# A change to a kernel

A Trainium2 kernel in raw Bass. Each change is traced through the code before it is run; then its result is given, and at the end why.

## The inputs

The reference program's inputs, by name, type and shape:

~~~text
x: float32 [4, 256, 256]
ctx_2048: float32 [4, 256, 256]
mask_Bx1xS2_ff0: float32 [4, 1, 256]
mask_1xSxS2_ff0: float32 [1, 256, 256]
g_xattn: float32 [4]
g_ffn: float32 [4]
L0_ffn_weight: float32 [256, 256]
L1_ffn_wg: float32 [32, 256]
L1_ffn_w1: float32 [32, 256, 96]
L1_ffn_v1: float32 [32, 256, 96]
L1_ffn_w2: float32 [32, 96, 256]
L2_xattn_Wq: float32 [256, 2048]
L2_xattn_bq: float32 [2048]
L2_xattn_Wk: float32 [256, 512]
L2_xattn_bk: float32 [512]
L2_xattn_Wv: float32 [256, 512]
L2_xattn_bv: float32 [512]
L2_xattn_Wo: float32 [2048, 256]
L2_xattn_qn_w: float32 [128]
L2_xattn_kn_w: float32 [128]
L2_ffn_router_logits: float32 [256, 8]
L2_ffn_gating_einsum: float32 [8, 2, 256, 256]
L2_ffn_linear: float32 [8, 256, 256]
L2_ffn_per_expert_scale: float32 [8]
L2_ffn_router_scale: float32 [256]
L3_xattn_ln_w: float32 [256]
L3_xattn_ln_b: float32 [256]
L3_xattn_wq: float32 [2048, 256]
L3_xattn_wq_scale: float32 []
L3_xattn_q_in_scale: float32 [256]
L3_xattn_wqx: float32 [2048, 256]
L3_xattn_wqx_scale: float32 []
L3_xattn_qx_in_scale: float32 [256]
L3_xattn_wk: float32 [1024, 256]
L3_xattn_wk_scale: float32 []
L3_xattn_k_in_scale: float32 [256]
L3_xattn_wv: float32 [1024, 256]
L3_xattn_wv_scale: float32 []
L3_xattn_v_in_scale: float32 [256]
L3_xattn_w_kv_x: float32 [2048, 256]
L3_xattn_qln_w: float32 [128]
L3_xattn_qln_b: float32 [128]
L3_xattn_kln_w: float32 [128]
L3_xattn_kln_b: float32 [128]
L3_xattn_qxln_w: float32 [128]
L3_xattn_qxln_b: float32 [128]
L3_xattn_kxln_w: float32 [128]
L3_xattn_kxln_b: float32 [128]
L3_xattn_wproj: float32 [256, 4096]
L3_xattn_proj_w_scale: float32 []
L3_xattn_proj_in_scale: float32 []
L3_xattn_proj_smooth: float32 [4096]
L3_ffn_wa: float32 [256, 16]
L3_ffn_rg: float32 [16, 256, 128]
L3_ffn_rgb: float32 [16, 128]
L3_ffn_rw1: float32 [16, 256, 128]
L3_ffn_rb1: float32 [16, 128]
L3_ffn_rw2: float32 [16, 128, 256]
L3_ffn_rb2: float32 [16, 256]
L3_ffn_sg: float32 [2, 256, 128]
L3_ffn_sgb: float32 [2, 128]
L3_ffn_sw1: float32 [2, 256, 128]
L3_ffn_sb1: float32 [2, 128]
L3_ffn_sw2: float32 [2, 128, 256]
L3_ffn_sb2: float32 [2, 256]
~~~

## The kernel

This version passes the check below. Parts that the changes do not touch are left out, as marked.

~~~python
import numpy as np
import concourse.bass as bass
import concourse.mybir as mybir
from contextlib import ExitStack
F32 = mybir.dt.float32
BF16 = mybir.dt.bfloat16
I32 = mybir.dt.int32
F32R = mybir.dt.float32r
U32 = mybir.dt.uint32
U16 = mybir.dt.uint16
ALU = mybir.AluOpType
ACT = mybir.ActivationFunctionType
AX = mybir.AxisListType
P = 128
B, S, D = 4, 256, 256
NT = B * S // P
# ... lines 17 to 19 left out
HALF = 512
# ... lines 21 to 25 left out
HEADS = 16
# ... lines 27 to 32 left out
COL, _at = {}, 0
for _name, _n in COLS:
    COL[_name] = (_at, _at + _n)
    _at += _n
NCOL = _at
class Steps:
    def __init__(self, eng, sem):
        self.eng, self.sem, self.base, self.k = eng, sem, 0, 0
    def mark(self, ins):
        ins.then_inc(self.sem, 1)
        self.k += 1
    def wait(self):
        self.eng.wait_ge(self.sem, self.base + self.k)
    def enter(self, i, per):
        self.outer, self.per = self.base + self.k, per
        self.base, self.k = self.outer + i * per, 0
    def leave(self, trips):
        assert self.k == self.per, (self.sem, self.k, self.per)
        self.base, self.k = self.outer + self.per * trips, 0
class Ffn:
    def __init__(self, name, layer, experts, width, blocks, func, biased, before=(0, 0, 0)):
        self.name, self.layer, self.E, self.F, self.FB, self.func, self.biased = (
            name, layer, experts, width, blocks, func, biased)
# ... lines 56 to 124 left out
L2F = Ffn("l2f", 2, 8, 128, 2, ACT.Gelu_apprx_tanh, False)
# ... lines 126 to 154 left out
PARTS = ((0, 4), (4, 6), (6, 8))
# ... lines 156 to 158 left out
def build(nc, T, out, we_dram, kv_first, kv_cross, rows_in, rows_out):
    ctx = ExitStack()
    with ctx:
# ... lines 162 to 171 left out
        ones_col = sb("ones_col", [P, 1])
        cols = sb("cols", [P, NCOL])
# ... lines 174 to 191 left out
        we = sb("we", [P, NT, 32])
        wshapes = [("k", [P, KB, 1024]), ("v", [P, KB, 1024]), ("q", [P, KB, 2048]), ("o", [P, HEADS, D])]
        with ExitStack() as a:
            wsets = [{n: sb(f"w{n}{i}", shape, where=a) for n, shape in wshapes} for i in range(2)]
        with ExitStack() as a:
            wo_raw = sb("wo_raw", [P, HEADS, D], where=a)
# ... lines 198 to 207 left out
            before = sb("before", [P, P], where=a)
# ... lines 209 to 230 left out
        w_high, w_low = ({n: sb(f"w{n}_{part}", shape, F32R) for n, shape in wshapes} for part in ("high", "low"))
# ... lines 232 to 272 left out
        with ExitStack() as a:
# ... lines 274 to 288 left out
            w13_hi = [sb(f"w13_hi{i}", [P, KB * 2 * 256], F32R, where=a) for i in range(2)]
            w2_hi = [sb(f"w2_hi{i}", [P, 2, D], F32R, where=a) for i in range(2)]
            with ExitStack() as low:
                w13 = [sb(f"w13_{i}", [P, KB * 2 * 256], where=low) for i in range(2)]
                w2 = [sb(f"w2_{i}", [P, 2, D], where=low) for i in range(2)]
            w13_lo = [sb(f"w13_lo{i}", [P, KB * 2 * 256], F32R, where=a) for i in range(2)]
            w2_lo = [sb(f"w2_lo{i}", [P, 2, D], F32R, where=a) for i in range(2)]
            gated = [sb(f"gated_{i}", [P, HALF], where=a) for i in range(2)]
        with ExitStack() as a:
            sb("act_hold", [P, 2, NTOK], where=a)
            lg = sb("lg", [P, NT, 32], where=a)
            lgx = sb("lgx", [P, NT, 32], where=a)
            ex = sb("ex", [P, NT, 32], where=a)
            msk = sb("msk", [P, NT, 32], where=a)
# ... lines 303 to 388 left out
        dve_step, pool_step, act_step = sem("dve_step"), sem("pool_step"), sem("act_step")
# ... lines 390 to 406 left out
        layer_done = sem("layer_done")
        out_done = sem("out_done")
        logits_ready, logit_sub, exp_ready = sem("logits_ready"), sem("logit_sub"), sem("exp_ready")
        we_ready, we_turned, we_t_ready, bias_prod = (sem("we_ready"), sem("we_turned"),
# ... lines 411 to 425 left out
        lw = {k: sem(f"l3_{k}") for k in ("w_in", "w_mid", "w_hi", "w_lo", "wo_in", "wo_hi", "wo_lo")}
# ... lines 427 to 474 left out
        def _(sp):
# ... lines 476 to 487 left out
            def packed_first(c):
                n13 = KB * 2 * P
# ... lines 490 to 580 left out
            def packed_weights(f):
# ... lines 582 to 595 left out
                for c in range(chunks - 2):
                    sp.wait_ge(s["w13_split"], c + 1)
# ... lines 598 to 603 left out
            def values_load(b):
# ... lines 605 to 607 left out
                if b >= 2:
                    sp.wait_ge(s["o_ready"], (b - 1) * HEADS)
                cols_ = slice(b % 2 * HALF, (b % 2 + 1) * HALF)
                sp.dma_start(v_tok[:, :, cols_], kv_first[b, 1].rearrange("j p d -> p j d")).then_inc(s["values_in"], 16)
            def values_load_cross(b, n):
# ... lines 613 to 615 left out
                sp.wait_ge(s["o_ready"], (b - 1) * HEADS + 8 * n + 8)
                sp.dma_start(v_tok[:, :, n * HALF:(n + 1) * HALF], kv_cross[b - B, 1, n].rearrange("j p d -> p j d"))\
                    .then_inc(s["values_in"], 16)
            def cross_query(n):
                part = (slice(None), slice(None), slice(n * HALF, (n + 1) * HALF))
                sp.wait_ge(at["l3x"]["proj_ready"], L3X.projection(B - 1, "q", n))
                if n:
                    sp.wait_ge(lw["w_in"], 16 * (6 + n))
                sp.dma_start(wsets[1]["q"][part], T["l3c_q"][part]).then_inc(lw["w_in"], 16)
# ... lines 625 to 627 left out
            def shared_weights():
                s, n13 = fs["l3f"], KB * 2 * P
                sp.wait_ge(at["l3x"]["norm_ready"], len(L3X.normed))
                sp.wait_ge(zeroed, 16 * 4)
                for i in range(2):
                    sp.dma_start(last_w13[i][:, :], T["l3f_w"][ROUTED + i][:, 0:n13]).then_inc(s[f"w13_in{i}"], 16)
                    sp.dma_start(last_w2[i][:, 0, :], T["l3f_w"][ROUTED + i][:, n13:n13 + D])\
                        .then_inc(s[f"w2_in{i}"], 16)
            def routed_weights():
                sp.wait_ge(lw["wo_lo"], 5)
                for e in range(ROUTED):
                    if e == ROUTED - 1:
                        sp.wait_ge(at["l3x"]["pt_ready"], L3X.total)
                    sp.dma_start(tile_w[e][:, :], T["l3f_w"][e]).then_inc(lw["wo_in"], 16)
# ... lines 642 to 674 left out
            sp.wait_ge(layer_done, 4)
# ... lines 676 to 680 left out
            sp.dma_start(wsets[1]["k"][:, :, :], T["l3s_k"]).then_inc(lw["w_in"], 16)
# ... lines 682 to 693 left out
            for first in range(0, LISTS, 40):
                n = min(40, LISTS - first)
                sp.dma_start(rows_in[first:first + n].rearrange("n p d -> p n d"),
                             zero_rows[:, :].unsqueeze(1).to_broadcast([P, n, ROW])).then_inc(zeroed, 16)
# ... lines 698 to 700 left out
            sp.dma_start(wo_raw[:, :, :], T["l3c_o"]).then_inc(lw["wo_in"], 16)
# ... lines 702 to 716 left out
        def _(pool):
            st = Steps(pool, pool_step)
# ... lines 719 to 723 left out
            st.wait()
# ... lines 725 to 728 left out
            def part_scales(count):
                for _ in range(count):
                    here = slice(n_ln[0] % B * TB, (n_ln[0] % B + 1) * TB)
# ... lines 732 to 736 left out
            def root_mean_square():
# ... lines 738 to 740 left out
            def attention(f, fill=lambda t: None):
# ... lines 742 to 754 left out
                def last_difference(g):
# ... lines 756 to 758 left out
                    pool.tensor_tensor(o_e4[:, g % 8, :], of[:, g % 4, :], om[g // 4 % 2][:, g % 4, :],
                                       ALU.subtract).then_inc(s["o_all"], 1)
                for t in range(-8, f.end):
# ... lines 762 to 765 left out
                    if f.fp8:
                        for k in range(2):
                            for q in f.fours_at(t - f.out_lag + 1 - k):
                                if q >= f.total // 4 - ROUNDED_BY_VECTOR:
                                    continue
                                last_difference(4 * q + 2 * k)
# ... lines 772 to 778 stand in the diff
                raw13 = slice(n13, 2 * n13) if apart else slice(0, n13)
                raw2 = (slice(0, f.F), slice(1, 2) if apart else slice(0, f.FB))
                def first(i, slot):
# ... lines 782 to 792 stand in the diff
                        pool.wait_ge(s["y_ready"], (i * 2 + slot - 1) * 4)
                    part = (slice(0, f.F), slice(0, f.FB))
                    st.mark(pool.tensor_tensor(w2_hi[slot][part], w2[slot][raw2],
                                               ones_col[0:f.F, :].unsqueeze(2).to_broadcast([f.F, f.FB, D]), ALU.mult))
                    st.wait()
                    pool.tensor_tensor(w2_lo[slot][part], w2[slot][raw2], w2_hi[slot][part].bitcast(F32),
                                       ALU.subtract).then_inc(s["w2_split"], 1)
                def pair(i, ahead=True):
                    second(i, 0)
                    if ahead:
                        first(i + 1, 0)
                    second(i, 1)
                if apart:
                    first(1, 0)
                else:
                    first(0, 0)
# ... lines 809 to 826 stand in the diff
                if t == 57:
# ... lines 828 to 834 stand in the diff
                pool.wait_ge(s["w13_hi"], i + 1)
                pool.tensor_tensor(last_w13_lo[i % 2][:, :], last_w13[i % 2][:, :],
                                   last_w13_hi[i % 2][:, :].bitcast(F32), ALU.subtract).then_inc(s["w13_split"], 1)
            def last_low_second(i):
                s = fs["l3f"]
                pool.wait_ge(s["w2_hi"], i + 1)
                pool.tensor_tensor(last_w2_lo[i % 2][:, :, :], last_w2[i % 2][:, :, :],
                                   last_w2_hi[i % 2][:, :, :].bitcast(F32), ALU.subtract).then_inc(s["w2_split"], 1)
# ... lines 843 to 849 stand in the diff
                    last_low_first((t - 123) // 2)
                if t in (124, 126):
                    last_low_second((t - 124) // 2)
                if t == 0:
                    pool.wait_ge(layer_done, 6)
                    pool.memset(zero_rows[:, 0:D], 0.0).then_inc(const_ready, 1)
                    pool.memset(zero_rows[:, D:D + 1], PAD_ROW).then_inc(const_ready, 1)
                    pool.memset(zero_rows[:, D + 1:ROW], 0.0).then_inc(const_ready, 1)
                if t == 66:
# ... lines 859 to 864 left out
                    st.mark(pool.memset(before[:, :], 1.0))
                    st.wait()
# ... lines 867 to 890 left out
        def _(pe):
# ... lines 892 to 1046 left out
            def experts(f):
                s = fs[f.name]
                def first(e, slot, started=True):
                    pe.wait_ge(s["w13_split"], e + 1)
                    whi, wlo = (w[slot][:, 0:KB * 2 * f.F * f.FB].rearrange("p (k g f) -> p k g f", k=KB, g=2)
                                for w in (w13_hi, w13_lo))
                    n = 0
                    for fb in range(f.FB):
                        for half in range(2):
                            u = e * f.units + n
                            if not (isinstance(e, int) and u < 2):
                                pe.wait_ge(s["prod_done"], u - 1)
                            for g in range(2):
                                for kb in range(KB):
                                    for q, (w, h) in enumerate(((whi, h_hi), (whi, h_lo), (wlo, h_hi))):
                                        mm = pe.matmul(ps[2 * g + n % 2][0:f.F, :],
                                                       w[:, kb, g, fb * f.F:(fb + 1) * f.F],
                                                       h[:, kb, half * HALF:(half + 1) * HALF],
                                                       start=kb == 0 and q == 0, stop=kb == KB - 1 and q == 2)
                            mm.then_inc(s["gu_ready"], 1)
                            n += 1
                def second(e, slot):
                    pe.wait_ge(s["w2_split"], e + 1)
                    pe.wait_ge(s["act_ready"], (e + 1) * f.units)
                    for t in range(NT):
                        if t % 2 == 0 and not (isinstance(e, int) and e == 0):
                            pe.wait_ge(s["y_added"], e * 4 - 4 + t // 2 + 1)
                        for fb in range(f.FB):
                            for q, (a_, w) in enumerate(((act_hi, w2_hi), (act_hi, w2_lo), (act_lo, w2_hi))):
                                mm = pe.matmul(ps[4 + t // 2][:, (t % 2) * D:(t % 2 + 1) * D],
                                               a_[slot][0:f.F, fb, t * P:(t + 1) * P], w[slot][0:f.F, fb, :],
                                               start=fb == 0 and q == 0, stop=fb == f.FB - 1 and q == 2)
                        if t % 2:
                            mm.then_inc(s["y_ready"], 1)
                splits[0] += 4
                pe.wait_ge(h_split, splits[0])
                first(0, 0)
                first(1, 1)
                pe.wait_ge(we_ready, f.layer)
                second(0, 0)
                with pe.Fori(1, f.E // 2) as i:
                    first(i * 2, 0)
                    second(i * 2 - 1, 1)
                    first(i * 2 + 1, 1)
                    second(i * 2, 0)
                second(f.E - 1, 1)
            def packed_experts(f):
# ... lines 1094 to 1111 left out
                def down(i, k, last=False):
                    c, slot, half = parts(i, k)
                    first = isinstance(i, int) and 4 * i + k < 2
# ... lines 1115 to 1324 left out
            def near_logits(part, n):
                first, last = PARTS[part]
# ... lines 1327 to 1336 left out
            def ranks(part):
                first, last = PARTS[part]
# ... lines 1339 to 1403 left out
            def tile_down(j):
# ... lines 1405 to 1407 left out
                n13 = KB * 2 * P
# ... lines 1409 to 1440 left out
        def _(sc_eng):
            act_e = sc_eng
            st = Steps(act_e, act_step)
# ... lines 1444 to 1613 left out
            for c in range(2):
                s, n13 = fs["l1f"], KB * 2 * P
# ... lines 1616 to 1618 left out
                act_e.activation(w2_hi[c][:, 0:1, :], w2[c][:, 1:2, :], ACT.Copy).then_inc(first_hi, 1)
# ... lines 1620 to 1628 left out
            def router(E, func, n_in):
                act_e.wait_ge(logit_sub, n_in)
                act_e.activation(ex[:, :, 0:E], lgx[:, :, 0:E], func).then_inc(exp_ready, 1)
            def experts(f, beside):
                s = fs[f.name]
                def high(e, slot, n):
                    act_e.wait_ge(s["prod_done"], e * f.units + n + 1)
                    dst = act_hi[slot][0:f.F, n // 2, (n % 2) * HALF:(n % 2 + 1) * HALF]
                    act_e.activation(dst, gated[n % 2][0:f.F, :], ACT.Copy).then_inc(s["hi_ready"], 1)
                def one(e, slot):
                    for n in range(f.units):
                        u = e * f.units + n
                        act_e.wait_ge(s["gu_ready"], u + 1)
                        if not (isinstance(e, int) and u < 2):
                            act_e.wait_ge(s["act_ready"], u - 1)
                        extra = {}
                        if f.biased:
                            a = COL["gate_b"][0]
                            extra["bias"] = cols[:, bass.ds(e + a, 1)]
                            act_e.activation(waited[:, n % 2:n % 2 + 1], gate[:, 0:1], ACT.Copy)
                        act_e.activation(gated[n % 2][0:f.F, :], ps[n % 2][0:f.F, :], f.func,
                                         **extra).then_inc(s["gated_ready"], 1)
                        if n:
                            high(e, slot, n - 1)
                        if isinstance(e, int):
                            beside(u)
                    high(e, slot, f.units - 1)
                one(0, 0)
                one(1, 1)
                with act_e.Fori(1, f.E // 2) as i:
                    one(i * 2, 0)
                    one(i * 2 + 1, 1)
            def packed_experts(f):
                s = fs[f.name]
                def high(i, k):
                    act_e.wait_ge(s["prod_done"], i * 4 + k + 1)
                    half = k % 2
                    act_e.activation(act1_hi[k // 2 % 2][:, half * HALF:(half + 1) * HALF], gated[half][:, :],
                                     ACT.Copy).then_inc(s["hi_ready"], 1)
# ... lines 1668 to 1677 left out
                for half in range(2):
                    act_e.wait_ge(we_turned, half + 1)
                    act_e.activation(we_rows[:, half * HALF:(half + 1) * HALF], ps[6 + half][0:EXPERTS1, :],
                                     ACT.Copy).then_inc(we_t_ready, 1)
# ... lines 1682 to 1686 left out
            def attention(f, fill=lambda t: None):
# ... lines 1688 to 1704 left out
                def value(u):
# ... lines 1706 to 1708 left out
                    if b:
                        act_e.wait_ge(s["o_ready"], (b - 1) * HEADS + 8 * n + 8)
                    act_e.activation(v_tok[:, j, n * HALF:(n + 1) * HALF], ps[f.bank(p)][:, :],
                                     ACT.Copy).then_inc(s["v_out"], 1)
                def put(u):
                    b, what, j, n, r = f.unit(u)
                    act_e.wait_ge(s["turn_ready"], r + 1)
                    if what == "q":
                        feat, at_ = q_feat, 4 * n
                        if b:
                            act_e.wait_ge(s["s_ready"], (b - 1) * HEADS + 4 * n + 4)
                    elif f.biased:
                        feat, at_ = k_feat, b % 2 * 4
                        if b >= 2:
                            act_e.wait_ge(s["s_ready"], (b - 1) * HEADS)
                    else:
                        feat, at_ = k_feat, 4 * n
                        if b:
                            act_e.wait_ge(s["s_ready"], (b - 1) * HEADS + 8 * n + 8)
# ... lines 1728 to 1733 left out
                def exps(g):
# ... lines 1735 to 1741 left out
                    ins.then_inc(s["exp_ready"], 1)
                def probs_out(g):
# ... lines 1744 to 1746 left out
                    act_e.activation(probs_t[g % 2][:, :, :].rearrange("p a s -> p (a s)"), ps[4][:, :],
                                     ACT.Copy).then_inc(s["pt_out"], 1)
# ... lines 1749 to 1782 left out
            router(32, ACT.Exp, 1)
            packed_experts(L1F)
            late = begin_late(FIRST_LN, h_tok)
            def second_copy(b, bank):
                act_e.wait_ge(part_turned, SECOND_LN * B + b + 1)
                act_e.activation(part(h_feat, b), two(bank), ACT.Copy).then_inc(part_out, 1)
            def second_high(b, source):
                act_e.activation(part(h_hi, b), source, ACT.Copy).then_inc(h_hi_ready, 1)
            def high_self(t):
# ... lines 1792 to 1801 left out
                if 0 <= p < 8:
                    what, kb, here = HIGH_SELF[p]
                    if p == 0:
                        act_e.wait_ge(lw["w_in"], 96)
                        act_e.wait_ge(at[L2X.name]["proj_ready"], len(L2X.projected))
                        act_e.wait_ge(lw["w_mid"], len(MID_SELF))
                    i = COL[what + "_in"][0] + kb
                    act_e.activation(w_high[what][:, kb, here], wsets[1][what][:, kb, here], ACT.Copy,
                                     scale=in_scale[:, i:i + 1]).then_inc(lw["w_hi"], 1)
            run(attention(L2X, high_self))
# ... lines 1812 to 1828 stand in the diff
                if t in HIGH_CROSS_AT:
                    n, kb = divmod(HIGH_CROSS_AT.index(t), KB)
                    here = slice(n * HALF, (n + 1) * HALF)
                    act_e.wait_ge(lw["w_mid"], len(MID_SELF) + MID_CROSS.index((kb, n)) + 1)
                    act_e.activation(w_high["q"][:, kb, here], wsets[1]["q"][:, kb, here], ACT.Copy,
                                     scale=in_scale[:, 6 + kb:7 + kb]).then_inc(lw["w_hi"], 1)
                if t in OUT_CROSS_AT:
                    p = OUT_CROSS_AT.index(t)
                    act_e.wait_ge(at["l3x"]["out_ready"], (B - 1) * HEADS + 4 * p + 4)
                    if p == 0:
                        act_e.wait_ge(lw["wo_in"], 80)
                    part = slice(4 * p, 4 * p + 4)
                    act_e.activation(w_high["o"][:, part, :], wo_raw[:, part, :], ACT.Copy)\
                        .then_inc(lw["wo_hi"], 1)
            def copy_near(b, bank):
                act_e.wait_ge(part_turned, NEAR_LN * B + b + 1)
                act_e.activation(part(h_feat, b), two(bank), ACT.Copy).then_inc(part_out, 1)
                act_e.activation(part(near_hi[b // 2], b % 2), two(bank), ACT.Copy).then_inc(near_hi_ready, 1)
            def last_high_first(i):
# ... lines 1848 to 1851 left out
                act_e.activation(last_w13_hi[i % 2][:, :], last_w13[i % 2][:, :], ACT.Copy)\
                    .then_inc(s["w13_hi"], 1)
            def last_high_second(i):
# ... lines 1855 to 1858 left out
                act_e.activation(last_w2_hi[i % 2][:, :, :], last_w2[i % 2][:, :, :], ACT.Copy)\
                    .then_inc(s["w2_hi"], 1)
            def last_gelu(i):
                f, s, a = L3F, fs["l3f"], COL["gate_b"][0] + ROUTED + i % 2
# ... lines 1863 to 1865 left out
                act_e.activation(near_gated[i % 2][:, :], ps[i % 2][:, :], ACT.Gelu, bias=cols[:, a:a + 1])\
                    .then_inc(s["gated_ready"], 1)
            def last_high(i):
                f, s = L3F, fs["l3f"]
                act_e.wait_ge(s["prod_done"], f.u0 + i + 1)
                act_e.activation(last_act_hi[i][:, 0, :], near_gated[i % 2][:, :], ACT.Copy)\
                    .then_inc(s["hi_ready"], 1)
            def near_router(part):
                here = slice(*PARTS[part])
                act_e.wait_ge(logit_sub, part + 3)
                act_e.activation(near_ex[:, here, 0:16], near_lgx[:, here, 0:16], ACT.Exp, scale=-1.0)\
                    .then_inc(exp_ready, 1)
# ... lines 1878 to 1914 left out
            def tile_copy(j):
                act_e.wait_ge(turned, TN + j + 1)
                act_e.activation(tile_feat[j % 2][:, :, :].rearrange("p k t -> p (k t)"), ps[j % 2][:, 0:D],
                                 ACT.Copy).then_inc(turned_out, 1)
# ... lines 1919 to 1942 left out
        def _(v):
            st = Steps(v, dve_step)
            ss, rs = Steps(v, source_step_done), Steps(v, round_step_done)
            def link(ins):
                st.mark(ins)
                st.wait()
# ... lines 1949 to 2018 left out
            def context_scales():
# ... lines 2020 to 2026 left out
                v.sem_inc(c_scaled, 1)
# ... lines 2028 to 2041 left out
            def first_scales():
# ... lines 2043 to 2047 left out
                v.sem_inc(w0_by_vector, 1)
# ... lines 2049 to 2064 left out
            def first_low(c):
                s, n13 = fs["l1f"], KB * 2 * P
                v.wait_ge(first_hi, c + 1)
                v.tensor_tensor(w13_lo[c][:, 0:n13], w13[c][:, n13:2 * n13], w13_hi[c][:, 0:n13].bitcast(F32),
                                ALU.subtract).then_inc(s["w13_split"], 1)
                v.tensor_tensor(w2_lo[c][:, 0:1, :], w2[c][:, 1:2, :], w2_hi[c][:, 0:1, :].bitcast(F32),
                                ALU.subtract).then_inc(s["w2_split"], 1)
            def part_low(b):
# ... lines 2073 to 2075 left out
                v.tensor_tensor(h_lo[here], h_feat[here], h_hi[here].bitcast(F32), ALU.subtract).then_inc(h_split, 1)
# ... lines 2077 to 2086 left out
            v.tensor_copy(c_max_rows[:, :], c_max[:, :].to_broadcast([16, P])).then_inc(max_in, 1)
# ... lines 2088 to 2165 left out
            v.sem_inc(layer_done, 3)
# ... lines 2167 to 2169 left out
            def topk_weights(E, layer):
                shape = [P, NT, E]
                link(v.tensor_tensor(we[:, :, 0:E], ex[:, :, 0:E], msk[:, :, 0:E], ALU.mult))
                link(v.tensor_reduce(rsum[:, :], we[:, :, 0:E], AX.X, ALU.add))
                link(v.reciprocal(rrec[:, :], rsum[:, :]))
                link(v.tensor_scalar(rrec[:, :], rrec[:, :], gate[:, 4 + layer:5 + layer], None, ALU.mult))
                link(v.tensor_tensor(we[:, :, 0:E], we[:, :, 0:E], spread(rrec[:, :], shape), ALU.mult))
            def shifted(E):
                link(v.tensor_reduce(rsum[:, :], lg[:, :, 0:E], AX.X, ALU.max))
                v.tensor_tensor(lgx[:, :, 0:E], lg[:, :, 0:E], spread(rsum[:, :], [P, NT, E]),
                                ALU.subtract).then_inc(logit_sub, 1)
            def top2_mask(vals, E):
                for t in range(NT):
                    ins = v.max(out=top8[:, t, :], in_=vals[:, t, 0:E])
                link(ins)
                for t in range(NT):
                    ins = v.max_index(out=idx8[:, t, :], in_max=top8[:, t, :], in_values=vals[:, t, 0:E])
                link(ins)
# ... lines 2188 to 2209 stand in the diff
                        if f.biased:
                            ins = v.scalar_tensor_tensor(g, ps[2 + n % 2][0:f.F, :],
                                                         cols[:, bass.ds(e + COL["up_b"][0], 1)],
                                                         g, ALU.add, ALU.mult)
                        else:
                            ins = v.tensor_tensor(g, ps[2 + n % 2][0:f.F, :], g, ALU.mult)
# ... lines 2216 to 2221 stand in the diff
                        v.wait_ge(s["y_ready"], e * 4 + c + 1)
                        if not (isinstance(e, int) and e == 0):
                            v.wait_ge(s["y_added"], e * 4 - 4 + c + 1)
                        for i in range(2):
                            t = 2 * c + i
                            ins = v.scalar_tensor_tensor(x_tok[:, t, :], ps[4 + c][:, i * D:(i + 1) * D],
                                                         we[:, t, bass.ds(e, 1)], x_tok[:, t, :],
# ... lines 2229 to 2231 left out
                def begin_last(c):
                    if c == 0:
                        v.wait_ge(s["y_added"], f.E * 4 - 3)
                        part_moments(LAST_LN, 0)
                    elif c == 1:
                        part_shift(LAST_LN, 0)
# ... lines 2238 to 2244 stand in the diff
                    combine(i * 2, 0)
                    add(i * 2 - 1)
                    combine(i * 2 + 1, 1)
                    add(i * 2)
                if f is L2F:
# ... lines 2250 to 2253 left out
            def packed_experts(f):
                s = fs[f.name]
                def low(i, k):
                    v.wait_ge(s["hi_ready"], i * 4 + k + 1)
                    half = k % 2
                    part = (slice(None), slice(half * HALF, (half + 1) * HALF))
                    v.tensor_tensor(act1_lo[k // 2 % 2][part], gated[half][:, :],
                                    act1_hi[k // 2 % 2][part].bitcast(F32), ALU.subtract)\
                        .then_inc(s["act_ready"], 1)
                def four(i):
                    for k in range(4):
                        v.wait_ge(s["gated_ready"], i * 4 + k + 1)
                        g = gated[k % 2][:, :]
                        st.mark(v.tensor_tensor(g, ps[2 + k % 2][:, :], g, ALU.mult))
                        if not (isinstance(i, int) and 4 * i + k < 1):
                            low(i, k - 1)
                        st.wait()
# ... lines 2271 to 2275 left out
                with v.Fori(1, f.E // 2) as i:
                    st.enter(i - 1, 4)
                    four(i)
                    st.leave(f.E // 2 - 1)
# ... lines 2280 to 2284 left out
                low(f.E // 2 - 1, 3)
# ... lines 2286 to 2292 left out
            def centre(w, kb, n, signal):
                raw = w[:, kb, n * HALF:(n + 1) * HALF].rearrange("p (h d) -> p h d", h=4)
# ... lines 2295 to 2311 left out
            v.wait_ge(exp_ready, 1)
            topk_weights(32, 1)
            v.sem_inc(we_ready, 1)
# ... lines 2315 to 2325 left out
            v.sem_inc(layer_done, 1)
# ... lines 2327 to 2331 left out
            def attention(f, gain, fill=lambda t: None):
                s = at[f.name]
                def source_step(b, i, step):
                    here = slice(b % B * S, (b % B + 1) * S)
                    name = f.sources(b)[i] + ("x_in" if f.kinds[b] == "cross" else "_in")
                    if b or i or step:
                        ss.wait()
# ... lines 2339 to 2359 left out
                    if step == 5:
                        ss.wait()
                        v.sem_inc(s["src_ready"], 1)
# ... lines 2363 to 2394 left out
                def normalise(u):
# ... lines 2396 to 2398 left out
                    dst = uraw[r % f.ring][:, :].rearrange("p (h d) -> p h d", h=4)
                    if f.fp8:
                        if r >= f.ring:
                            v.wait_ge(s["turn_ready"], r - f.ring + 1)
                        raw = raw_unit(f, u).rearrange("p (h d) -> p h d", h=4)
                    else:
                        raw = dst
# ... lines 2406 to 2414 left out
                def recips(g):
                    v.wait_ge(s["exp_ready"], g + 1)
# ... lines 2417 to 2419 left out
                def round_step(q, step):
# ... lines 2421 to 2425 left out
                    rs.wait()
# ... lines 2427 to 2432 left out
                    else:
# ... lines 2434 to 2440 left out
                        rs.wait()
                        v.wait_ge(s["out_ready"], 4 * q - 4)
                        g = 4 * q % 8
                        v.tensor_tensor(o_e4[:, g:g + 4, :], of[:, :, :], m_, ALU.subtract).then_inc(s["o_all"], 4)
                def finish(b):
                    v.wait_ge(s["out_ready"], (b + 1) * HEADS)
# ... lines 2447 to 2449 left out
                    v.sem_inc(s["y_added"], 1)
# ... lines 2451 to 2473 left out
            def beside_l2x(t):
                late_norms(FIRST_LN, t)
                if t == 33:
                    v.wait_ge(lw["w_in"], 96)
                if t == 0:
                    for i, name in enumerate(("wq_s", "wk_s", "wv_s", "wqx_s")):
                        link(v.tensor_scalar(in_scale[:, 2 * i:2 * i + 2], cols[:, 2 * i:2 * i + 2], col(name), None,
                                             ALU.mult))
                    v.wait_ge(lw["w_in"], 80)
                if 1 <= t < 49 and t % 4 == 1:
                    what, kb, n = MID_SELF[t // 4]
                    centre(wsets[1][what], kb, n, lw["w_mid"])
# ... lines 2486 to 2489 left out
                if 57 <= t < 65:
                    what, kb, here = HIGH_SELF[t - 57]
                    i = COL[what + "_in"][0] + kb
                    v.wait_ge(lw["w_hi"], t - 56)
                    v.scalar_tensor_tensor(w_low[what][:, kb, here], wsets[1][what][:, kb, here],
                                           in_scale[:, i:i + 1], w_high[what][:, kb, here].bitcast(F32),
                                           ALU.mult, ALU.subtract).then_inc(lw["w_lo"], 1)
# ... lines 2497 to 2503 left out
            v.sem_inc(layer_done, 1)
            part_moments(SECOND_LN, 3)
            part_shift(SECOND_LN, 3)
            link(v.tensor_tensor(rsum[:, :], rstd[:, :], rstd[:, :], ALU.mult))
            link(v.tensor_tensor(rsum[:, :], rsum[:, :], mv[:, :, 1], ALU.mult))
            v.tensor_scalar(var_eps[:, :], rsum[:, :], 1e-6, None, ALU.add).then_inc(ln_var, B)
            second_low(3)
            v.wait_ge(ln_rstd, (SECOND_LN + 2) * B)
# ... lines 2512 to 2525 stand in the diff
                v.wait_ge(quantised, (NEAR_LN - 1) * B + b + 1)
                link(v.scalar_tensor_tensor(x_tok[:, tiles(b), :], h_near[:, tiles(b), 0:D], gate[:, 7:8],
                                            x_tok[:, tiles(b), :], ALU.mult, ALU.add))
            def near_low(b):
                v.wait_ge(near_hi_ready, b + 1)
                v.wait_ge(part_out, NEAR_LN * B + b + 1)
                cols_ = slice(b % 2 * S, (b % 2 + 1) * S)
                v.tensor_tensor(near_lo[b // 2][:, :, cols_], h_feat[:, :, b * S:(b + 1) * S],
                                near_hi[b // 2][:, :, cols_].bitcast(F32), ALU.subtract).then_inc(near_split, 1)
            def part_tiles(part):
                return slice(*PARTS[part])
            def near_logits(part):
# ... lines 2538 to 2542 left out
                v.sem_inc(logit_sub, 1)
            def near_best(part):
                here, E = part_tiles(part), 16
                v.wait_ge(exp_ready, part + 3)
# ... lines 2547 to 2557 left out
            def near_masks(part):
                here, E = part_tiles(part), 16
                shape = [P, here.stop - here.start, E]
                it = iota_f[:, 0:E].unsqueeze(1).to_broadcast(shape)
                for q, dst in ((0, near_msk), (1, near_lgx)):
                    link(v.tensor_tensor(dst[:, here, 0:E], it, near_idxf[:, here, q:q + 1].to_broadcast(shape),
                                         ALU.is_equal))
                link(v.tensor_tensor(near_msk[:, here, 0:E], near_msk[:, here, 0:E], near_lgx[:, here, 0:E], ALU.add))
                v.sem_inc(masks_ready, 1)
            def near_weights(part):
# ... lines 2568 to 2572 left out
                v.sem_inc(we_ready, 1)
# ... lines 2574 to 2585 left out
            def places(part):
# ... lines 2587 to 2600 left out
                v.sem_inc(place_ready, 1)
# ... lines 2602 to 2607 left out
            def last_low(i):
                f, s = L3F, fs["l3f"]
                v.wait_ge(s["hi_ready"], f.u0 + i + 1)
                v.tensor_tensor(last_act_lo[i][:, 0, :], near_gated[i % 2][:, :],
                                last_act_hi[i][:, 0, :].bitcast(F32), ALU.subtract).then_inc(s["act_ready"], 1)
            def last_add(half):
# ... lines 2614 to 2620 left out
                v.sem_inc(bias_added, 1)
# ... lines 2622 to 2651 left out
            def beside_l3x(t):
                late_norms(LAST_LN, t)
                if t in MID_CROSS_AT:
                    kb, n = MID_CROSS[MID_CROSS_AT.index(t)]
                    v.wait_ge(lw["w_in"], 16 * (6 + n + 1))
                    centre(wsets[1]["q"], kb, n, lw["w_mid"])
                if t - 1 in HIGH_CROSS_AT:
# ... lines 2659 to 2661 left out
                    v.wait_ge(lw["w_hi"], len(HIGH_SELF) + p + 1)
                    v.scalar_tensor_tensor(w_low["q"][part], wsets[1]["q"][part], in_scale[:, 6 + kb:7 + kb],
                                           w_high["q"][part].bitcast(F32), ALU.mult, ALU.subtract)\
                        .then_inc(lw["w_lo"], 1)
                toward_l3f(t)
            run(attention(L3X, coef[:, 0:1], beside_l3x))
            v.sem_inc(layer_done, 1)
            part_moments(NEAR_LN, 3)
            def tile_map():
# ... lines 2671 to 2690 left out
                v.sem_inc(place_ready, 1)
# ... lines 2692 to 2751 left out
    I = {k: np.asarray(a) for k, a in inputs.items()}
# ... lines 2753 to 2817 left out
~~~

## The check

Each version is built for the chip and then run in the instruction-level simulator with its race detector on. The run must end, and the outputs must be finite and agree with the reference within bounds. A version can fail by a data race, a semaphore race, a deadlock, NaN or inf, wrong values, a read of memory that it has not written, or a refusal by the build. The simulator fills memory that was never written with NaN and refuses most reads of bytes that still belong to an earlier tile.

## Change 1, to the kernel above

~~~diff
--- before.py
+++ after.py
@@ -772,7 +772,7 @@
                                 last_difference(4 * q + 2 * k + 1)
                     fill(t)
                     yield
-            def split_weights(f, begun=lambda: None, first_split=lambda: None):
+            def split_weights(f, first_split=lambda: None, after_pair=lambda i: None):
                 s = fs[f.name]
                 n13 = KB * 2 * f.F * f.FB
                 apart = f is L1F
@@ -782,11 +782,15 @@
                     pool.wait_ge(s[f"w13_in{slot}"], i * 16 + 16)
                     if apart and not (isinstance(i, int) and i == 0):
                         pool.wait_ge(s["gu_ready"], (i * 2 + slot - 1) * 2)
-                    st.mark(pool.tensor_tensor(w13_hi[slot][:, 0:n13], w13[slot][:, raw13],
-                                               ones_col[:, :].to_broadcast([P, n13]), ALU.mult))
-                    st.wait()
-                    pool.tensor_tensor(w13_lo[slot][:, 0:n13], w13[slot][:, raw13],
-                                       w13_hi[slot][:, 0:n13].bitcast(F32), ALU.subtract).then_inc(s["w13_split"], 1)
+                    for at0 in range(0, n13, HALF):
+                        here = slice(at0, at0 + HALF)
+                        raw = slice(raw13.start + at0, raw13.start + at0 + HALF)
+                        st.mark(pool.tensor_tensor(w13_hi[slot][:, here], w13[slot][:, raw],
+                                                   ones_col[:, :].to_broadcast([P, HALF]), ALU.mult))
+                        st.wait()
+                        low = pool.tensor_tensor(w13_lo[slot][:, here], w13[slot][:, raw],
+                                                 w13_hi[slot][:, here].bitcast(F32), ALU.subtract)
+                    low.then_inc(s["w13_split"], 1)
                 def second(i, slot):
                     pool.wait_ge(s[f"w2_in{slot}"], i * 16 + 16)
                     if apart and not (isinstance(i, int) and i == 0):
@@ -809,18 +813,28 @@
                     first_split()
                     first(0, 1)
                     pair(0)
-                begun()
-                with pool.Fori(1, f.E // 2 - 1) as i:
-                    st.enter(i - 1, 4)
-                    first(i, 1)
-                    pair(i)
-                    st.leave(f.E // 2 - 2)
+                if apart:
+                    with pool.Fori(1, f.E // 2 - 1) as i:
+                        st.enter(i - 1, 3 + n13 // HALF)
+                        first(i, 1)
+                        pair(i)
+                        st.leave(f.E // 2 - 2)
+                else:
+                    for i in range(1, f.E // 2 - 1):
+                        first(i, 1)
+                        pair(i)
+                        after_pair(i)
                 first(f.E // 2 - 1, 1)
                 pair(f.E // 2 - 1, False)
-            def low_output(raw_o, part=slice(0, HEADS), n=1):
+            def low_output(raw_o, part, n):
                 pool.wait_ge(lw["wo_hi"], n)
-                pool.tensor_tensor(w_low["o"][:, part, :], raw_o[:, part, :], w_high["o"][:, part, :].bitcast(F32),
-                                   ALU.subtract).then_inc(lw["wo_lo"], 1)
+                return pool.tensor_tensor(w_low["o"][:, part, :], raw_o[:, part, :],
+                                          w_high["o"][:, part, :].bitcast(F32), ALU.subtract)
+            def low_self(i):
+                for h in range(8 * (i - 1), 8 * i, 2):
+                    low = low_output(wsets[1]["o"], slice(h, h + 2), 1)
+                if i == 2:
+                    low.then_inc(lw["wo_lo"], 1)
             split_weights(L1F)
             part_scales(B)
             def scales_second(t):
@@ -828,7 +842,7 @@
                     part_scales(3)
             run(attention(L2X, scales_second))
             part_scales(1)
-            split_weights(L2F, lambda: low_output(wsets[1]["o"]), root_mean_square)
+            split_weights(L2F, root_mean_square, low_self)
             part_scales(B)
             def last_low_first(i):
                 s = fs["l3f"]
@@ -843,7 +857,7 @@
             def low_cross(t):
                 if t - 1 in OUT_CROSS_AT:
                     p = OUT_CROSS_AT.index(t - 1)
-                    low_output(wo_raw, slice(4 * p, 4 * p + 4), p + 2)
+                    low_output(wo_raw, slice(4 * p, 4 * p + 4), p + 2).then_inc(lw["wo_lo"], 1)
                 if t in (112, 113, 127):
                     part_scales(1)
                 if t in (123, 125):
@@ -1812,17 +1826,13 @@
             centre_part(SECOND_LN, 3, h_tok)
             second_copy(3, ps[5])
             second_high(3, two(ps[5]))
-            router(8, ACT.Exp, 2)
-            def high_output(u):
-                if u == 2:
-                    act_e.wait_ge(layer_done, 5)
-                    act_e.wait_ge(lw["wo_in"], 64)
-                if 2 <= u < 6:
-                    heads = slice(4 * (u - 2), 4 * (u - 1))
-                    copied = act_e.activation(w_high["o"][:, heads, :], wsets[1]["o"][:, heads, :], ACT.Copy)
-                    if u == 5:
-                        copied.then_inc(lw["wo_hi"], 1)
-            experts(L2F, high_output)
+            act_e.wait_ge(layer_done, 5)
+            act_e.wait_ge(lw["wo_in"], 64)
+            act_e.activation(w_high["o"][:, :, :], wsets[1]["o"][:, :, :], ACT.Copy).then_inc(lw["wo_hi"], 1)
+            def router_second(u):
+                if u == 1:
+                    router(8, ACT.Exp, 2)
+            experts(L2F, router_second)
             late_last = begin_late(LAST_LN, h_late)
             def high_cross(t):
                 late_last(t)
@@ -2188,22 +2198,22 @@
                 link(v.tensor_copy(idxf[:, :, :], idx8[:, :, :]))
                 shape = [P, NT, E]
                 it = iota_f[:, 0:E].unsqueeze(1).to_broadcast(shape)
-                for q, dst in ((0, msk), (1, lgx)):
+                for q, dst in ((0, msk), (1, we)):
                     link(v.tensor_tensor(dst[:, :, 0:E], it, idxf[:, :, q:q + 1].to_broadcast(shape), ALU.is_equal))
-                link(v.tensor_tensor(msk[:, :, 0:E], msk[:, :, 0:E], lgx[:, :, 0:E], ALU.add))
+                link(v.tensor_tensor(msk[:, :, 0:E], msk[:, :, 0:E], we[:, :, 0:E], ALU.add))
             def second_low(b):
                 v.wait_ge(h_hi_ready, B + b + 1)
                 v.wait_ge(part_out, SECOND_LN * B + b + 1)
                 here = (slice(None), slice(None), slice(b * S, (b + 1) * S))
                 v.tensor_tensor(h_lo[here], h_feat[here], h_hi[here].bitcast(F32), ALU.subtract).then_inc(h_split, 1)
-            def experts(f):
+            def experts(f, between):
                 s = fs[f.name]
                 def low(e, slot, n):
                     v.wait_ge(s["hi_ready"], e * f.units + n + 1)
                     part = (slice(0, f.F), n // 2, slice((n % 2) * HALF, (n % 2 + 1) * HALF))
                     v.tensor_tensor(act_lo[slot][part], gated[n % 2][0:f.F, :], act_hi[slot][part].bitcast(F32),
                                     ALU.subtract).then_inc(s["act_ready"], 1)
-                def combine(e, slot):
+                def combine(e, slot, between=lambda n: None):
                     for n in range(f.units):
                         v.wait_ge(s["gated_ready"], e * f.units + n + 1)
                         g = gated[n % 2][0:f.F, :]
@@ -2216,6 +2226,7 @@
                         ins.then_inc(s["prod_done"], 1)
                         if n:
                             low(e, slot, n - 1)
+                        between(n)
                     low(e, slot, f.units - 1)
                 def add(e, then=lambda c: None):
                     for c in range(4):
@@ -2238,7 +2249,7 @@
                     elif c == 2:
                         v.wait_ge(s["y_added"], f.E * 4 - 1)
                         part_moments(LAST_LN, 1)
-                combine(0, 0)
+                combine(0, 0, between)
                 combine(1, 1)
                 add(0)
                 with v.Fori(1, f.E // 2) as i:
@@ -2512,14 +2523,17 @@
             link(v.tensor_scalar(rsum[:, :], rrec[:, :], float(D) ** -0.5, None, ALU.mult))
             link(v.tensor_tensor(lg[:, :, 0:8], logits_in(1, 8), spread(rsum[:, :], [P, NT, 8]), ALU.mult))
             shifted(8)
-            v.wait_ge(exp_ready, 2)
-            top2_mask(lg, 8)
-            topk_weights(8, 2)
-            a = COL["expert_scale"][0]
-            link(v.tensor_tensor(we[:, :, 0:8], we[:, :, 0:8],
-                                 cols[:, a:a + 8].unsqueeze(1).to_broadcast([P, NT, 8]), ALU.mult))
-            v.sem_inc(we_ready, 1)
-            experts(L2F)
+            def second_routing(n):
+                if n == 1:
+                    top2_mask(lg, 8)
+                if n == 2:
+                    v.wait_ge(exp_ready, 2)
+                    topk_weights(8, 2)
+                    a = COL["expert_scale"][0]
+                    link(v.tensor_tensor(we[:, :, 0:8], we[:, :, 0:8],
+                                         cols[:, a:a + 8].unsqueeze(1).to_broadcast([P, NT, 8]), ALU.mult))
+                    v.sem_inc(we_ready, 1)
+            experts(L2F, second_routing)
             v.sem_inc(layer_done, 1)
             part_moments(LAST_LN, 2)
             def residual(b):
~~~

### Trace

1. Hunks in order.
 - Pool `split_weights`: new parameters. `first` cuts w13_hi/w13_lo into 512-column chunks and puts one w13_split increment on the last low.
 - The Fori stays for L1F with `enter(i - 1, 3 + n13 // HALF)`. L2F is unrolled in Python with `after_pair(i)`.
 - `low_output` returns its instruction. `low_self` does the layer-3 self output weights in eight pieces and one wo_lo increment. `low_cross` adds its own increment.
 - ACT: the w_high["o"] copy becomes one instruction before the experts, and the router moves to `beside` at u == 1.
 - Vector: `top2_mask` uses `we` as scratch instead of lgx. `combine` gets a `between` hook, and the layer-2 routing runs at n == 1 and n == 2 of expert 0.

2. Step counts on Pool. L1F is `apart`, with raw13 = slice(n13, 2*n13) inside a w13 of KB*2*256 = 1024 columns (KB = 2). `first_low` uses n13 = KB*2*P = 512. So n13 // HALF = 1, and a trip marks first 1, second 1, first 1, second 1 = 4, while the argument is 3 + 1 = 4. `leave` asserts `self.k == self.per`, and 4 == 4. The formula would be wrong for two chunks (6 against 5), but that case takes the unrolled branch, where `wait` uses base + k with plain integers.

3. The unrolled loop. L2F has E = 8, so i = 1, 2. Trip 1 is first(1,1), second(1,0), first(2,0), second(1,1). Trip 2 is the same with 2 and 3. Then come first(3,1), second(3,0), second(3,1). With the prologue first(0,0), first(0,1), pair(0), each expert is split once, giving w13_split 8. DMA waits are i*16+16: 32, 48, 64. These match the old register values.

4. Does chunking break the in-place layout? w13 lives in scope `low`, which closes before w13_lo is allocated, so w13_lo lies on w13. For L2F, n13 = 2*2*128*2 = 1024: chunks 0:512 and 512:1024. Low chunk 0 destroys w13[0:512]; high chunk 1 reads w13[512:1024], which is untouched. Low chunk 1 reads and writes the same columns. For L1F the one chunk reads 512:1024 and writes 0:512, as before. The high-to-low read is covered by `st.wait()` in each chunk.

5. The increment sits only on the last low. Does it cover low chunk 0? All operands keep the same partitions, each Q7 core goes through instructions in order on its own 16 partitions, and the Trainium skill's GPSIMD page says an instruction completes once all eight cores are done. So the last low's completion implies the earlier one's. The cross-core stale read on that page needs a different core's partitions, which does not occur here. PE's wait w13_split >= e + 1 therefore covers both chunks.

6. `low_self`. i = 1: range(0, 8, 2), heads 0..7. i = 2: range(8, 16, 2), heads 8..15. All 16 heads are covered, and `low.then_inc(lw["wo_lo"], 1)` fires once. With four from `low_cross`, routed_weights' `wait_ge(lw["wo_lo"], 5)` is still met. Each piece waits wo_hi >= 1, and the cross pieces wait p + 2, from 2 to 5. ACT gives 1, then one per cross part: consistent.
 Can later use of wsets[1]["o"] arrive before these late reads? low_self(2) precedes first(3,1) on Pool, PE needs w13_split 8 for expert 7, and layer_done 6 follows from its output. Users behind layer_done 6 or wo_lo are ordered.

7. ACT's early copy. It waits layer_done 5 and wo_in 64. Vector runs `v.sem_inc(layer_done, 1)` for layer 2 attention before part_moments(SECOND_LN, 3). The counts are 3, 4, 5, and ACT has already finished second_high(3), which depends on later vector work. So that wait is already satisfied. The DMA giving wo_in 64 is in left-out lines; formerly it had to come before u == 2 of expert 0, now slightly earlier. Nothing printed makes that load depend on the router or on the first two units. Old readers of w_high["o"] are covered by layer_done 5. The [P, 16, 256] copy is an ordinary SBUF access.

8. Deadlock check over expert 0, units 0..3.
 - ACT: gated 0; gated 1, high 0, router (waits logit_sub 2); gated 2 (waits act_ready 1), high 1; gated 3 (act_ready 2), high 2.
 - Vector: `shifted(8)` raises logit_sub before any combine. n=0 product. n=1 product, low 0 (hi_ready 1, before the router on ACT), top2_mask. n=2 product needs gated_ready 3, low 1 needs hi_ready 2, both after ACT's router and needing from Vector act_ready 1 and prod_done 2, already given. Then exp_ready 2 is met and we_ready rises.
 - PE: first(0,0) and first(1,1) need only prod_done up to 6; u = 7 waits 6. PE stops at we_ready 2 before second(0,0), and vector's hook at n=2 needs only gu_ready 3. No cycle.

9. Scratch hazards. ACT's exp may still read lgx while top2_mask runs, since the exp_ready wait moved. The mask now writes msk and `we`, not lgx, so that conflict is closed by `((0, msk), (1, we))`. Who reads `we` then? Layer-1 readers are finished through layer 1's outputs. topk_weights then overwrites we[:, :, 0:8] with ex * msk under link, after the mask sum was linked. The expert scaling is linked before `v.sem_inc(we_ready, 1)`, and vector's own add(0) comes after combine(1,1). Same-engine reads are all behind st.wait.

10. Overlay hazard: lg, lgx, ex, msk are in a second scope, after `act_hold` of [P, 2, NTOK] (8 KiB), and alias the first scope's left-out buffers. Routing now overlaps writes of expert 0: ACT high 0 writes act_hi[0] and vector low 0 writes act_lo[0] before top2_mask reads lg. If the 4 KiB after the hold were act_lo[0], the logits would be overwritten. The hold is the size of one act slot, which spares the first one. If act_hi[1] comes next, its first write is high(1, 1, 0), waiting prod_done 5, given by combine(1,1) after the routing is complete. Lines 274 to 288 are left out, so the order is not shown; the printed declaration style, one list of two slots per name, would put act_hi[1] there. w13_hi and gated come later in the scope.

11. Hook plumbing: `combine(0, 0, between)` passes the outer function; inner default is a no-op, so the Fori body and Steps stay clean. The vector's links fall outside the Fori. Vector's sole printed `experts` call passes second_routing. The ACT hook runs only for integer e, and u == 1 occurs once. PSUM logits are read into lg before expert 0's combine, ahead of PE's second(0,0), which waits we_ready.

12. Weighing. Counts, wait cycles and chunk order all close. The riskiest new access is the routing scratch, alive beside expert 0's activation writes, closed only as far as `act_hold` and the prod_done 5 wait show. The lgx conflict is closed by the move to `we`. No certain fault was met; the forecast is a pass, with the left-out buffer order as the main doubt, which would show as wrong values or a race.

Verdict before the run: it passes the check (chance of passing: 80 in 100).

### Result

The version passed the check. It also gave the right result on a Trainium2 chip.

## Why change 1 passed

A near version failed with a data race:

~~~text
RaceCondition: Single-core race (core 0)
WRITE(lgx) without proper synchronization with prior op READ(lgx) which is Activation instruction #682, but this WRITE is only synchronized with Activation instructions through #681.
Prior Instruction I-11074 : ACT Activation wait:S[logit_sub]>=2 out=[dt.float32@ex_set:[[256, 128], [32, 8], [1, 8]]] in=[dt.float32@lgx_set:[[256, 128], [32, 8], [1, 8]], 0, 1, 0] func=ActivationFunctionType.Exp  update:S[exp_ready]++1
[cut]
~~~

From that version to this one:

~~~diff
--- before.py
+++ after.py
@@ -2199,7 +2199,7 @@
                 shape = [P, NT, E]
                 it = iota_f[:, 0:E].unsqueeze(1).to_broadcast(shape)
-                for q, dst in ((0, msk), (1, lgx)):
+                for q, dst in ((0, msk), (1, we)):
                     link(v.tensor_tensor(dst[:, :, 0:E], it, idxf[:, :, q:q + 1].to_broadcast(shape), ALU.is_equal))
-                link(v.tensor_tensor(msk[:, :, 0:E], msk[:, :, 0:E], lgx[:, :, 0:E], ALU.add))
+                link(v.tensor_tensor(msk[:, :, 0:E], msk[:, :, 0:E], we[:, :, 0:E], ALU.add))
             def second_low(b):
                 v.wait_ge(h_hi_ready, B + b + 1)
~~~

The riskiest place is the logits scratch. Before the change, Vector ran `v.wait_ge(exp_ready, 2)` ahead of `top2_mask(lg, 8)`, so ACT's exp had finished reading `lgx` before the mask code wrote it.

The change runs `top2_mask` at n == 1 of expert 0 and waits for `exp_ready` only at n == 2. ACT runs `router(8, ACT.Exp, 2)` after unit 1's activation and `high(e, slot, 0)`. Before the mask, the latest ACT signal that Vector has waited for is `hi_ready` 1, so nothing orders it after the exp.

The near version kept `(1, lgx)`. Its message names a write of `lgx` against the ACT exp #682, synchronised only through #681. #681 is likely the `high` copy that gives `hi_ready` 1.

This version writes the second mask to `we`, which the exp does not touch. Vector alone writes `we` here, each step under `link`. `topk_weights` overwrites it only after the mask sum, and PE waits for `we_ready` before `second(0, 0)`.

The rule, that a write needs a wait reaching the prior reader on another engine, is shown by the message; the skill's overview also calls unsynchronised concurrent access to the same memory a real hazard. The near version on a chip: not run.

The trace in hindsight. Step 9 decided it: it saw that the `exp_ready` wait had moved and closed the conflict with `((0, msk), (1, we))`. Recounted: one-chunk trips mark 4, expert 0 meets `act_ready` 1 and 2 without a cycle, and `low_self` plus four cross parts give `wo_lo` 5. Step 10 rested on left-out declarations for what lies under the scratch, and step 7 on the unseen load behind `wo_in` 64 and unseen Vector work. The pass settles both doubts for this schedule in the simulator, and the chip run gave the right result, though neither shows the omitted layout.

To carry over. When a wait on another engine's completion is moved later, list every buffer that engine's instruction reads or writes and check each access now ahead of the wait, scratch reuse included.
